# A change to a kernel

A Trainium2 kernel in Tile. Each change is traced through the code before it is run; then its result is given, and at the end why.

## The inputs

From the reference program:

~~~python
kernel_name = 'mk_cond_resid_d2_seqx_r2_6e4bb0'
_drawn_inputs = setup_inputs
def setup_inputs(seed: int=0):
    np.random.seed(seed)
    _w = jnp.asarray
    def _rec_inputs():
        import jax
        import jax.numpy as jnp
        _rk = jax.random.key(seed)
        x = -1.528e-05 + 0.9999 * jax.random.normal(jax.random.fold_in(_rk, 1), (128, 128, 512), jnp.float32)
        _lenS = 128 - jax.random.randint(jax.random.fold_in(_rk, 7), (128,), 0, max(1, 128 // 4) + 1, jnp.int32)
        _lenS2 = 128 - jax.random.randint(jax.random.fold_in(_rk, 8), (128,), 0, max(1, 128 // 4) + 1, jnp.int32)
        cond_1024 = -0.00608245 + 1.00131 * jax.random.normal(jax.random.fold_in(_rk, 11), (128, 512), jnp.float32)
        return (x, cond_1024)
    x, cond_1024 = _rec_inputs()
    def _L0_cond_setup():
        import jax, jax.numpy as jnp
        import numpy as np
        LATENT = 512
        key = jax.random.key(seed)
        k1, k2, k3, k4 = jax.random.split(key, 4)
        B, T, D = (64, 256, LATENT)
        h_t = jax.random.normal(k1, (B, D), dtype=jnp.float32)
        z = jax.random.normal(k2, (B, T, D), dtype=jnp.float32)
        bound = 1.0 / np.sqrt(2 * D)
        W = jax.random.uniform(k3, (D, 2 * D), minval=-bound, maxval=bound, dtype=jnp.float32)
        b = jax.random.uniform(k4, (D,), minval=-bound, maxval=bound, dtype=jnp.float32)
        alpha = jnp.full((D,), 0.1, dtype=jnp.float32)
        return {'h_t': h_t, 'z': z, 'W': W, 'b': b, 'alpha': alpha}
    _L0_cond_all = _L0_cond_setup()
    _L0_cond_in = {k: v for k, v in _L0_cond_all.items() if k in ('W', 'b', 'alpha')}
    del _L0_cond_all
    def _L1_cond_setup():
        import jax, jax.numpy as jnp
        import numpy as np
        N, T, D, H = (64, 256, 512, 512)
        key = jax.random.key(seed)
        k1, k2, k3, k4 = jax.random.split(key, 4)
        x = jax.random.normal(k1, (N, T, D), dtype=jnp.float32)
        h0 = jax.random.normal(k2, (N, H), dtype=jnp.float32)
        Wx = jax.random.normal(k3, (D, H), dtype=jnp.float32) / jnp.sqrt(jnp.float32(D))
        Wh = jax.random.normal(k4, (H, H), dtype=jnp.float32) / jnp.sqrt(jnp.float32(H))
        b = jnp.zeros((H,), dtype=jnp.float32)
        return {'x': x, 'h0': h0, 'Wx': Wx, 'Wh': Wh, 'b': b}
    _L1_cond_all = _L1_cond_setup()
    _L1_cond_in = {k: v for k, v in _L1_cond_all.items() if k in ('Wx', 'Wh', 'b')}
    del _L1_cond_all
    return {'x': x, 'cond_1024': cond_1024, 'L0_cond_W': _L0_cond_in['W'], 'L0_cond_b': _L0_cond_in['b'], 'L0_cond_alpha': _L0_cond_in['alpha'], 'L1_cond_Wx': _L1_cond_in['Wx'], 'L1_cond_Wh': _L1_cond_in['Wh'], 'L1_cond_b': _L1_cond_in['b']}
def setup_inputs(seed=0):
    import zlib
    import numpy as np
    out = dict(_drawn_inputs(seed))
    spreads = {'L0_cond_alpha': (0.10000000149011612, 0.6), 'L1_cond_b': (0.0, 0.1)}
    factors = {'L0_cond_b': 26.719}
    for name, (base, spread) in spreads.items():
        noise = np.random.default_rng([zlib.crc32(name.encode()), seed]).standard_normal(out[name].shape)
        drawn = base * np.exp(spread * noise) if base else spread * noise
        out[name] = jnp.asarray(drawn.astype(out[name].dtype))
    for name, factor in factors.items():
        out[name] = (out[name] * factor).astype(out[name].dtype)
    return out
~~~

## The kernel

This version passes the check below.

~~~python
from contextlib import ExitStack
import concourse.bass as bass
import concourse.tile as tile
from concourse import mybir
from concourse._compat import with_exitstack
F32 = mybir.dt.float32
AF = mybir.ActivationFunctionType
ALU = mybir.AluOpType
@with_exitstack
def kernel_body(
    ctx: ExitStack,
    tc: tile.TileContext,
    x: bass.AP,
    cond: bass.AP,
    w0: bass.AP,
    b0: bass.AP,
    alpha: bass.AP,
    wx1: bass.AP,
    wh1: bass.AP,
    b1: bass.AP,
    out: bass.AP,
):
    nc = tc.nc
    N, T, D = x.shape
    P = 128
    C = D // P
    Q = 4
    S = 32
    G = 4
    H = G // 2
    NG = T // G
    AHEAD = 2 * G
    LAG = 2 * G + 1
    assert N == P and D == Q * C * S and T % G == 0
    const = ctx.enter_context(tc.tile_pool(name="const", bufs=1))
    xpool = ctx.enter_context(tc.tile_pool(name="xpool", bufs=5))
    opool = ctx.enter_context(tc.tile_pool(name="opool", bufs=3))
    tpool = ctx.enter_context(tc.tile_pool(name="tpool", bufs=5))
    spool = ctx.enter_context(tc.tile_pool(name="spool", bufs=1))
    cpool = ctx.enter_context(tc.tile_pool(name="cpool", bufs=1))
    hpool = ctx.enter_context(tc.tile_pool(name="hpool", bufs=2))
    work = ctx.enter_context(tc.tile_pool(name="work", bufs=2))
    psum = ctx.enter_context(tc.tile_pool(name="psum", bufs=1, space=bass.MemoryType.PSUM))
    plan = []
    def at(time, fn, *args):
        plan.append((time, len(plan), fn, args))
    STATE, PRODUCT, DEEP = 3.57, 1.73, 1.56
    OUTER = 1, 5, 6, 3, 7, 2, 4
    def shares(t):
        g, k = divmod(t, G)
        if t < 5:
            return {3: [(0, 1, OUTER[5:6])], 4: [(0, 1, OUTER[6:])]}.get(t, [])
        said = (
            [(1, g - 2, OUTER[4:])], [(0, g + 1, OUTER[:4])],
            [(0, g + 1, OUTER[4:])], [(1, g - 1, OUTER[:4])],
        )[k]
        return [x for x in said if 0 <= x[1] < NG]
    start, clock = [], 24.3
    for t in range(T + LAG + 4):
        start.append(clock)
        layers = (t < T) + (t >= LAG)
        busy = STATE * layers + (STATE + 0.6 if t < G - 1 else 0.0)
        for layer, g, which in shares(t):
            busy += (DEEP if layer == 0 and g > 1 else PRODUCT) * len(which)
        clock += max(busy, STATE + (3.0 if t < T else 0.7))
    x_in = {}
    x_view = x.rearrange("(a i) t (q r) -> t q i a r", i=S, q=Q)
    o_view = out.rearrange("(a i) t (q r) -> t q i a r", i=S, q=Q)
    both = (nc.sync, nc.scalar)
    def load_x(t, engines=(nc.sync,)):
        x_in[t] = xpool.tile([P, C, P], F32, tag="x", name=f"x_{t}")
        for q in range(Q):
            engines[q % len(engines)].dma_start(out=x_in[t][q * S : (q + 1) * S], in_=x_view[t, q])
    def store(t, o):
        for q in range(Q):
            engine = both[q % 2] if t == T - 1 else nc.sync
            engine.dma_start(out=o_view[t, q], in_=o[q * S : (q + 1) * S])
    w_in = {}
    def load_w0(h, name):
        view = w0.rearrange("(a i) (h q r) -> h q i a r", i=S, h=2, q=Q)[h]
        tile_ = tpool.tile([P, C, G, P], F32, tag="T", name=f"{name}_in")
        w_in[name] = tile_.rearrange("p a m r -> p (a m) r")
        for q in range(Q):
            both[q % 2].dma_start(out=w_in[name][q * S : (q + 1) * S], in_=view[q])
    def load_w1(w, name):
        view = w.rearrange("(q c j) n -> q j c n", q=Q, c=C)
        tile_ = tpool.tile([P, C, G, P], F32, tag="T", name=f"{name}_in")
        w_in[name] = tile_.rearrange("p c m r -> p c (m r)")
        for q in range(Q):
            nc.sync.dma_start(out=w_in[name][q * S : (q + 1) * S], in_=view[q])
    rows = const.tile([S, 3, S], F32, tag="rows", name="rows")
    turned = const.tile([S, 3, S], F32, tag="turned", name="turned")
    per_feature = const.tile([P, 3, C], F32, tag="per_feature", name="per_feature")
    leak = const.tile([P, C], F32, tag="leak", name="leak")
    cond_in = work.tile([P, C, P], F32, tag="s", name="cond_in")
    condT = const.tile([P, C, P], F32, tag="condT", name="condT")
    def load_small():
        nc.gpsimd.memset(rows, 0.0)
        for i, v in enumerate((b0, alpha, b1)):
            nc.gpsimd.dma_start(
                out=rows[: Q * C, i], in_=v.rearrange("(a j) -> a j", j=S)
            )
        cond_view = cond.rearrange("(a i) (q r) -> q i a r", i=S, q=Q)
        for q in range(Q):
            nc.gpsimd.dma_start(out=cond_in[q * S : (q + 1) * S], in_=cond_view[q])
    def small_vectors():
        nc.vector.transpose(turned, rows)
        for q in range(Q):
            nc.vector.tensor_copy(
                per_feature[q * S : (q + 1) * S], turned[:, :, q * C : (q + 1) * C]
            )
        nc.vector.tensor_scalar(leak, per_feature[:, 1], -1.0, 1.0, ALU.mult, ALU.add)
    def from_natural(dst, src):
        nc.vector.transpose(
            dst.rearrange("p c (a i) -> p c a i", i=S), src.rearrange("p a (c j) -> p c a j", j=S)
        )
    def to_natural(dst, src):
        nc.vector.transpose(
            dst.rearrange("p a (c j) -> p c a j", j=S), src.rearrange("p c (a i) -> p c a i", i=S)
        )
    def transpose_w0(w_T, name, kc):
        nc.vector.transpose(
            w_T[:, kc].rearrange("p m (q i) -> p m q i", i=S),
            w_in[name].rearrange("p (q m) (c j) -> p c m q j", q=Q, j=S)[:, kc],
        )
    def permute_w1(w_P, name, kc):
        nc.scalar.copy(
            w_P[:, kc].rearrange("p m (q j) -> p m q j", q=Q),
            w_in[name][:, kc].rearrange("p (q m j) -> p m q j", q=Q, m=C),
        )
    PAIRS = {
        "left": {1: (0, 0), 2: (0, 1), 4: (1, 1)}, "right": {1: (0, 0), 2: (1, 0), 3: (1, 1)},
    }
    SUM = {5: 0, 6: 1, 7: 2, 3: 3}
    COMBINATION = {5: 0, 6: 1, 7: 2, 4: 3}
    def sums(eng, out, a, which):
        one, two, op = {
            5: (lambda: a(1, 0), lambda: a(1, 1), ALU.add),
            6: (lambda: out(0), lambda: a(0, 0), ALU.subtract),
            7: (lambda: a(0, 0), lambda: a(1, 0), ALU.subtract),
            3: (lambda: a(0, 1), lambda: out(1), ALU.subtract),
        }[which]
        eng.tensor_tensor(out(SUM[which]), one(), two(), op)
    def combinations(eng, out, b, which):
        one, two = {
            5: (lambda: b(0, 1), lambda: b(0, 0)),
            6: (lambda: b(1, 1), lambda: out(0)),
            7: (lambda: b(1, 1), lambda: b(0, 1)),
            4: (lambda: b(1, 0), lambda: out(1)),
        }[which]
        eng.tensor_tensor(out(COMBINATION[which]), one(), two(), ALU.subtract)
    banks = {}
    def bank(tag, name):
        banks[tag] = psum.tile([P, 4, P], F32, tag=tag, name=f"{tag}_{name}")
    class Layer:
        X, V, V2 = "B0", "B1", "A1"
        def __init__(self, name):
            self.name = name
            self.S, self.kept, self.pre, self.state = {}, {}, {}, {}
            self.w = const.tile([P, C, C, P], F32, tag=f"w{name}", name=f"w{name}")
            self.wh = const.tile([P, C, C, P], F32, tag=f"wh{name}", name=f"wh{name}")
            self.wc = const.tile([P, 4, 2, 2, P], F32, tag=f"wc{name}", name=f"wc{name}")
        def block(self, k, n):
            return self.w[:, 2 * k : 2 * k + 2, 2 * n : 2 * n + 2, :]
        def combine_weights(self, which, eng):
            combinations(eng, lambda j: self.wc[:, j], self.block, which)
        def act(self, g, i, k):
            return ring[g][:, 2 * k : 2 * k + 2, H * i : H * i + H, :]
        def add_up(self, g, which):
            if which == 5:
                self.S[g] = spool.tile(
                    [P, 4, 2, H, P], F32, tag=f"s{self.name}", name=f"s{self.name}_{g}"
                )
            sums(nc.gpsimd, lambda j: self.S[g][:, j], lambda i, k: self.act(g, i, k), which)
        def left(self, g, i):
            return self.S[g][:, SUM[i]] if i in SUM else self.act(g, *PAIRS["left"][i])
        def right(self, i):
            return self.wc[:, COMBINATION[i]] if i in COMBINATION else self.block(*PAIRS["right"][i])
        def multiply(self, g, i, tag, first):
            if first:
                bank(tag, f"{self.name}_{g}_{i}")
            ps = banks[tag].rearrange("p (m h) b -> p m (h b)", m=2)
            a, w = self.left(g, i), self.right(i)
            for m in range(2):
                for c in range(2):
                    nc.tensor.matmul(
                        ps[:, m], w[:, c, m, :], a[:, c],
                        start=first and m == 0 and c == 0, stop=c == 1, skip_group_check=True,
                    )
        def evacuate(self, dst, tag, half):
            for m in range(2):
                f = 2 * half + m
                nc.scalar.activation(
                    dst[:, 2 * m : 2 * m + 2], banks[tag][:, 2 * m : 2 * m + 2], AF.Identity,
                    bias=per_feature[:, 2, f : f + 1],
                )
        def keep(self, g, i, tag, half):
            s = spool.tile([P, 4, P], F32, tag=f"k{self.name}_{i}", name=f"k{self.name}_{g}_{i}")
            self.evacuate(s, tag, half)
            self.kept[i] = s
        def result(self, g, i, half):
            self.pre[g, i, half] = cpool.tile(
                [P, 4, P], F32, tag=f"c{self.name}_{i}{half}", name=f"c{self.name}_{g}_{i}{half}"
            )
            return self.pre[g, i, half]
        def add(self, g, i, half, tag, kept):
            nc.vector.tensor_tensor(self.result(g, i, half), banks[tag], self.kept[kept], ALU.add)
        def last(self, g, tag):
            self.evacuate(self.result(g, 1, 0), tag, 0)
        def products(self, g, which, time):
            X, V, V2 = self.X, self.V, self.V2
            plan_of = {
                1: (X, True, self.keep, (g, "p1", X, 0)),
                5: (V, True, self.keep, (g, "p5", V, 1)),
                6: (X, False, self.keep, (g, "u2", X, 1)),
                3: (V, False, self.add, (g, 0, 1, V, "u2")),
                7: (X, False, self.add, (g, 1, 1, X, "p5")),
                2: (V2, True, self.add, (g, 0, 0, V2, "p1")),
                4: (X, False, self.last, (g, X)),
            }
            for i in which:
                tag, first, fn, args = plan_of[i]
                at(time, self.multiply, g, i, tag, first)
                time += PRODUCT
                at(time + 0.05, fn, *args)
            return time
        def from_inputs(self, t, half):
            g, k = divmod(t, G)
            return self.pre[g, k // H, half][:, k % H :: H]
        def state_bank(self, t, half):
            self.state[t, half] = psum.tile(
                [P, 2, P], F32, tag=f"r{half}{self.name}", name=f"r{half}{self.name}_{t}"
            )
            return self.state[t, half]
        def seed(self, t, half):
            nc.scalar.copy(self.state_bank(t, half), self.from_inputs(t, half))
        def state_product(self, t, half, h):
            alone = (t, half) not in self.state
            ps = self.state_bank(t, half) if alone else self.state[t, half]
            for m in range(2):
                for c in range(C):
                    nc.tensor.matmul(
                        ps[:, m], self.wh[:, c, 2 * half + m, :], h[t - 1][:, c],
                        start=alone and m == 0 and c == 0, stop=c == C - 1, skip_group_check=True,
                    )
    INNER = 1, 2, 6, 3, 7, 4, 5
    class DeepLayer(Layer):
        X, V, V2 = "A0", "B0", "B0"
        def __init__(self, name):
            super().__init__(name)
            self.wi = const.tile([P, 2, 4, 4, P], F32, tag=f"wi{name}", name=f"wi{name}")
            self.inner, self.parts = {}, {}
        def combine_inner(self, kind, which, eng):
            out = self.wi[:, kind]
            if kind == 0:
                w = self.w.rearrange("p (k a) (n b) f -> p a b k n f", a=2, b=2)
                out = out.rearrange("p (k n) j f -> p j k n f", k=2)
                combinations(eng, lambda j: out[:, j], lambda a, b: w[:, a, b], which)
            else:
                combinations(eng, lambda j: out[:, :, j], lambda a, b: self.wc[:, :, a, b], which)
        def add_up_inner(self, g, kind, which, eng):
            if kind == 0 and which == 5:
                self.inner[g] = spool.tile([P, 2, 4, 4, P], F32, tag="inner", name=f"inner_{g}")
            out = self.inner[g][:, kind]
            if kind == 0:
                x = ring[g].rearrange("p (k a) (i b) n -> p b a i k n", a=2, b=2)
                out = out.rearrange("p (i k) j n -> p j i k n", i=2)
                sums(eng, lambda j: out[:, j], lambda b, a: x[:, b, a], which)
            else:
                sums(eng, lambda j: out[:, :, j], lambda b, a: self.S[g][:, :, a, b], which)
        def left_inner(self, g, outer, i):
            if outer in SUM:
                if i in SUM:
                    return self.inner[g][:, 1, SUM[outer], SUM[i]]
                b, a = PAIRS["left"][i]
                return self.S[g][:, SUM[outer], a, b]
            row, col = PAIRS["left"][outer]
            if i in SUM:
                return self.inner[g][:, 0, 2 * row + col, SUM[i]]
            b, a = PAIRS["left"][i]
            return ring[g][:, 2 * col + a, 2 * row + b]
        def right_inner(self, outer, i):
            if outer in COMBINATION:
                o = COMBINATION[outer]
                if i in COMBINATION:
                    return self.wi[:, 1, o, COMBINATION[i]]
                return self.wc[(slice(None), o) + PAIRS["right"][i]]
            k, n = PAIRS["right"][outer]
            if i in COMBINATION:
                return self.wi[:, 0, 2 * k + n, COMBINATION[i]]
            a, b = PAIRS["right"][i]
            return self.w[:, 2 * k + a, 2 * n + b]
        def multiply_deep(self, g, outer, tag, first):
            for n, i in enumerate(INNER):
                part, place = divmod(n, 4)
                if first and place == 0:
                    bank(f"{tag}{part}", f"{self.name}_{g}_{outer}")
                nc.tensor.matmul(
                    banks[f"{tag}{part}"][:, place], self.right_inner(outer, i),
                    self.left_inner(g, outer, i),
                    start=first and place == 0, stop=True, skip_group_check=True,
                )
        def halves(self, tag, other):
            return ((banks[f"{tag}0"], other[:, 0:4]), (banks[f"{tag}1"][:, 0:3], other[:, 4:7]))
        def keep_deep(self, g, i, tag):
            self.kept[i] = spool.tile([P, 7, P], F32, tag=f"k{self.name}_{i}", name=f"k{self.name}_{g}_{i}")
            for ps, s in self.halves(tag, self.kept[i]):
                nc.scalar.copy(s, ps)
        def part(self, g, i, half, fresh):
            if fresh:
                self.parts[g, i] = cpool.tile(
                    [P, 2, 7, P], F32, tag=f"c{self.name}_{i}", name=f"c{self.name}_{g}_{i}"
                )
            return self.parts[g, i][:, half]
        def add_deep(self, g, i, half, tag, kept):
            c = self.part(g, i, half, half == 1)
            k = self.kept[kept]
            for (ps, out), (_, s) in zip(self.halves(tag, c), self.halves(tag, k)):
                nc.vector.tensor_tensor(out, ps, s, ALU.add)
        def last_deep(self, g, tag):
            for ps, out in self.halves(tag, self.part(g, 1, 0, False)):
                nc.scalar.copy(out, ps)
        def products_deep(self, g, which, time):
            plan_of = {
                1: ("A", True, self.keep_deep, (g, "p1", "A")),
                5: ("B", True, self.keep_deep, (g, "p5", "B")),
                6: ("A", False, self.keep_deep, (g, "u2", "A")),
                3: ("B", False, self.add_deep, (g, 0, 1, "B", "u2")),
                7: ("A", False, self.add_deep, (g, 1, 1, "A", "p5")),
                2: ("B", True, self.add_deep, (g, 0, 0, "B", "p1")),
                4: ("A", False, self.last_deep, (g, "A")),
            }
            for i in which:
                tag, first, fn, args = plan_of[i]
                at(time, self.multiply_deep, g, i, tag, first)
                time += DEEP
                at(time + 0.05, fn, *args)
            return time
        def evacuate(self, dst, tag, half):
            nc.scalar.copy(dst, banks[tag])
        def result(self, g, i, half):
            return self.part(g, i, half, half == 1)[:, 0:4]
        def gather(self, t, eng):
            g, k = divmod(t, G)
            c = self.parts[g, k // H]
            if k % H == 0:
                p1_p5 = c[:, :, 0:7:6]
                eng.tensor_tensor(c[:, :, 2:4], c[:, :, 2:4], p1_p5, ALU.add)
            else:
                eng.tensor_tensor(c[:, :, 4], c[:, :, 4], c[:, :, 2], ALU.add)
        def bank_of(self, t):
            self.state[t] = psum.tile([P, 2, 4, P], F32, tag="ra", name=f"ra_{t}")
            return self.state[t][:, :, 0:2]
        def seed_deep(self, t):
            g, k = divmod(t, G)
            c = self.parts[g, k // H]
            out = self.bank_of(t)
            if g == 1:
                nc.scalar.copy(out, c[:, :, k % H : 4 : H])
            elif k % H == 0:
                nc.vector.tensor_tensor(out, c[:, :, 0:3:2], c[:, :, 1:4:2], ALU.add)
            else:
                u3 = c[:, :, 4:5].broadcast_to([P, 2, 2, P])
                nc.vector.tensor_tensor(out, c[:, :, 5:7], u3, ALU.add)
        def state_product(self, t, half, h):
            for m in range(2):
                for c in range(C):
                    nc.tensor.matmul(
                        self.state[t][:, half, m], self.wh[:, c, 2 * half + m, :], h[t - 1][:, c],
                        start=False, stop=c == C - 1, skip_group_check=True,
                    )
        def input_product(self, t):
            g, k = divmod(t, G)
            ps = self.bank_of(t)
            for c in range(C):
                for m in range(C):
                    nc.tensor.matmul(
                        ps[:, m // 2, m % 2], self.w[:, c, m, :], ring[g][:, c, k],
                        start=c == 0 and m % 2 == 0, stop=False, skip_group_check=True,
                    )
    L0, L1 = DeepLayer("a"), Layer("b")
    ring = {}
    h0, h1, s0 = {-1: condT}, {-1: condT}, {}
    two = (slice(0, 2), slice(2, 4))
    def prepare_x(t):
        g, k = divmod(t, G)
        if k == 0:
            ring[g] = tpool.tile([P, C, G, P], F32, tag="T", name=f"T_{g}")
        from_natural(ring[g][:, :, k, :], x_in.pop(t))
    def at_of(t):
        g, k = divmod(t, G)
        return ring[g][:, :, k]
    def gate0(t, i):
        if i == 0:
            s0[t] = work.tile([P, C, P], F32, tag="s", name=f"s_{t}")
            h0[t] = hpool.tile([P, C, P], F32, tag="h0", name=f"h0_{t}")
        for m in range(2):
            f = 2 * i + m
            nc.scalar.activation(
                s0[t][:, f], L0.state[t][:, i, m], AF.Sigmoid, bias=per_feature[:, 0, f : f + 1]
            )
    def mix0(t, i):
        s = s0[t]
        nc.vector.tensor_tensor(s[:, two[i]], s[:, two[i]], at_of(t)[:, two[i]], ALU.mult)
        for m in (2 * i, 2 * i + 1):
            nc.vector.scalar_tensor_tensor(
                s[:, m], h0[t - 1][:, m], leak[:, m : m + 1], s[:, m], ALU.mult, ALU.add
            )
    def tanh0(t, i):
        nc.scalar.activation(h0[t][:, two[i]], s0[t][:, two[i]], AF.Tanh)
    def residual(t, i, h):
        r = at_of(t)[:, two[i]]
        nc.gpsimd.tensor_tensor(r, r, h[t][:, two[i]], ALU.add)
    def tanh1(t, i):
        if i == 0:
            h1[t] = hpool.tile([P, C, P], F32, tag="h1", name=f"h1_{t}")
        ps = L1.state.pop((t, i))
        if t == 0:
            first = work.tile([P, 2, P], F32, tag="first", name=f"first_{i}")
            nc.vector.tensor_tensor(first, ps, L1.from_inputs(t, i), ALU.add)
            ps = first
        nc.scalar.activation(h1[t][:, two[i]], ps, AF.Tanh)
    def finish(t):
        o = opool.tile([P, C, P], F32, tag="o", name=f"o_{t}")
        to_natural(o, at_of(t))
        store(t, o)
    at(0.0, load_small)
    at(0.1, load_w0, 1, "wz")
    at(0.2, load_x, 0, both)
    for n, t in enumerate((4, 5, 6, 7)):
        at(0.3 + 0.01 * n, load_x, t, (both[t % 2],))
    at(0.4, load_w0, 0, "wh0")
    at(0.5, load_x, 1)
    at(12.5, small_vectors)
    at(9.5, prepare_x, 0)
    at(9.51, load_x, 2)
    for kc in range(C):
        at(10.0 + 0.6 * kc, transpose_w0, L0.w, "wz", kc)
    at(11.9, L0.input_product, 0)
    for t, time in ((4, 12.6), (5, 13.3), (6, 14.7), (7, 15.4)):
        at(time, prepare_x, t)
    for i, time in ((5, 14.0), (6, 16.1), (7, 16.8), (4, 17.5)):
        at(time, L0.combine_weights, i, nc.vector)
    for i, time in ((5, 16.2), (6, 17.4), (3, 18.7), (7, 20.0)):
        at(time, L0.add_up, 1, i)
    L0.products(1, OUTER[:1], 14.4)
    L0.products(1, OUTER[1:5], 17.4)
    at(18.2, from_natural, condT, cond_in)
    for kc in range(C):
        at(18.9 + 0.6 * kc, transpose_w0, L0.wh, "wh0", kc)
    at(start[0] + 1.0, prepare_x, 1)
    at(start[0] + 1.01, load_x, 3)
    at(start[0] + 1.02, load_w1, wx1, "wx")
    at(start[0] + 1.03, load_w1, wh1, "wh1")
    at(start[1] + 1.0, prepare_x, 2)
    at(start[2] + 1.0, prepare_x, 3)
    for kc in range(C):
        at(start[3] + 5.0 + 0.5 * kc, permute_w1, L1.w, "wx", kc)
        at(start[4] + 5.0 + 0.5 * kc, permute_w1, L1.wh, "wh1", kc)
    for n, i in enumerate((5, 6, 7, 4)):
        at(start[1] + 1.3 * n, L0.combine_inner, 0, i, nc.gpsimd)
        at(start[2] + 1.3 * n, L0.combine_inner, 1, i, nc.gpsimd)
        at(start[5] + 1.3 * n, L1.combine_weights, i, nc.gpsimd)
    for t in range(T + LAG):
        g, k = divmod(t, G)
        now = start[t]
        if AHEAD <= t + AHEAD < T:
            at(now + 0.01, load_x, t + AHEAD)
        if t < T:
            for i in range(2):
                end = now + STATE * (1 + i) / 2
                at(now + STATE * i / 2, L0.state_product, t, i, h0)
                at(end + 0.05, gate0, t, i)
                at(end + 0.5, mix0, t, i)
                at(end + 1.75, tanh0, t, i)
                at(end + 2.3, residual, t, i, h0)
            if G <= t + 1 < T:
                if t + 1 >= 2 * G:
                    at(now + 1.0, L0.gather, t + 1, nc.vector)
                at(start[G] - 0.9 if t == G - 1 else end + 1.74, L0.seed_deep, t + 1)
            now += STATE
        if t < G - 1:
            at(now + 0.6, L0.input_product, t + 1)
            now += STATE
        u = t - LAG
        if u >= 0:
            for i in range(2):
                end = now + STATE * (1 + i) / 2
                at(now + STATE * i / 2, L1.state_product, u, i, h1)
                at(end + 0.05, tanh1, u, i)
                if u + 1 < T:
                    at(end + 0.5 if (u + 1) % G else now + STATE + 2 * PRODUCT + 0.1, L1.seed, u + 1, i)
                at(end + 0.6, residual, u, i, h1)
            at(end + 1.4, finish, u)
            now += STATE
        for layer, group, which in shares(t):
            if layer == 1:
                now = L1.products(group, which, now)
            elif group == 1:
                now = L0.products(group, which, now)
            else:
                now = L0.products_deep(group, which, now)
        if t < G:
            at((start[2] + 1.1, start[3] + 0.5, start[3] + 1.2, start[3] + 4.5)[t], prepare_x, t + AHEAD)
        elif t + AHEAD < T:
            at(max(start[t] + 2 * STATE + 1.5, 0.3 * start[t] + 0.7 * start[t + 1]), prepare_x, t + AHEAD)
        if k == 0 and t > 0:
            a, b = start[t], start[t + 1]
            at_ = lambda f: a + f * (b - a)
            if g + 1 < NG:
                for i, f in ((5, 0.0), (6, 0.12), (3, 0.4), (7, 0.5)):
                    at(at_(f), L0.add_up, g + 1, i)
                for i, f in ((5, 0.5), (6, 0.56), (3, 0.62), (7, 0.68)):
                    at(at_(f), L0.add_up_inner, g + 1, 0, i, nc.vector)
                for i, time in ((5, at_(0.85)), (6, at_(0.92)), (3, b + 0.01), (7, b + 0.02)):
                    at(time, L0.add_up_inner, g + 1, 1, i, nc.vector)
            if 0 <= g - 1 < NG:
                for n, i in enumerate((5, 6, 3, 7)):
                    one, after = start[t + 1 + n // 2], start[t + 2 + n // 2]
                    at(one + (0.04, 0.55)[n % 2] * (after - one), L1.add_up, g - 1, i)
    with tc.manual_schedule():
        for _, _, fn, args in sorted(plan, key=lambda p: p[:2]):
            fn(*args)
_INS = [
    "x", "cond_1024", "L0_cond_W", "L0_cond_b", "L0_cond_alpha",
    "L1_cond_Wx", "L1_cond_Wh", "L1_cond_b",
]
_OUTS = [((128, 128, 512), "float32")]
def kernel(**inputs):
    import numpy as _np
    import concourse.bacc as _bacc
    import concourse.tile as _tile
    from concourse import mybir as _mybir
    from concourse.bass_utils import run_bass_kernel_spmd as _run
    nc = _bacc.Bacc("TRN2", target_bir_lowering=False, num_devices=1)
    arrays, args = {}, []
    for name in _INS:
        a = _np.ascontiguousarray(inputs[name])
        arrays[f"in_{name}_dram"] = a
        args.append(nc.dram_tensor(f"in_{name}_dram", a.shape, _mybir.dt.from_np(a.dtype), kind="ExternalInput").ap())
    for i, (shape, dtype) in enumerate(_OUTS):
        dt = _mybir.dt.from_np(_np.dtype(dtype))
        args.append(nc.dram_tensor(f"out_{i}_dram", shape, dt, kind="ExternalOutput").ap())
    with _tile.TileContext(nc) as tc:
        kernel_body(tc, *args)
    r = _run(nc, [arrays], core_ids=[0])
    got = tuple(r.results[0][f"out_{i}_dram"] for i in range(len(_OUTS)))
    return got[0]
~~~

## The check

Each version is built for the chip and then run in the instruction-level simulator with its race detector on. The run must end, and the outputs must be finite and agree with the reference within bounds. A version can fail by a data race, a semaphore race, a deadlock, NaN or inf, wrong values, a read of memory that it has not written, or a refusal by the build. The simulator fills memory that was never written with NaN and refuses most reads of bytes that still belong to an earlier tile. Tile gives a tile its slot at its first write; tiles of one tag take their slots in the order in which the code first writes them, while other ready work may be reordered; a deadlock over slots is found when the kernel is built.

## Change 1, to the kernel above

~~~diff
--- before.py
+++ after.py
@@ -340,14 +340,10 @@
             nc.scalar.copy(dst, banks[tag])
         def result(self, g, i, half):
             return self.part(g, i, half, half == 1)[:, 0:4]
-        def gather(self, t, eng):
-            g, k = divmod(t, G)
-            c = self.parts[g, k // H]
-            if k % H == 0:
-                p1_p5 = c[:, :, 0:7:6]
-                eng.tensor_tensor(c[:, :, 2:4], c[:, :, 2:4], p1_p5, ALU.add)
-            else:
-                eng.tensor_tensor(c[:, :, 4], c[:, :, 4], c[:, :, 2], ALU.add)
+        def gather(self, g, i, eng):
+            c = self.parts[g, i]
+            eng.tensor_tensor(c[:, :, 2:4], c[:, :, 2:4], c[:, :, 0:7:6], ALU.add)
+            eng.tensor_tensor(c[:, :, 4], c[:, :, 4], c[:, :, 2], ALU.add)
         def bank_of(self, t):
             self.state[t] = psum.tile([P, 2, 4, P], F32, tag="ra", name=f"ra_{t}")
             return self.state[t][:, :, 0:2]
@@ -475,8 +471,6 @@
                 at(end + 1.75, tanh0, t, i)
                 at(end + 2.3, residual, t, i, h0)
             if G <= t + 1 < T:
-                if t + 1 >= 2 * G:
-                    at(now + 1.0, L0.gather, t + 1, nc.vector)
                 at(start[G] - 0.9 if t == G - 1 else end + 1.74, L0.seed_deep, t + 1)
             now += STATE
         if t < G - 1:
@@ -491,7 +485,7 @@
                 if u + 1 < T:
                     at(end + 0.5 if (u + 1) % G else now + STATE + 2 * PRODUCT + 0.1, L1.seed, u + 1, i)
                 at(end + 0.6, residual, u, i, h1)
-            at(end + 1.4, finish, u)
+            at(start[t + 1] + 0.6 if u + 1 < T else end + 1.4, finish, u)
             now += STATE
         for layer, group, which in shares(t):
             if layer == 1:
@@ -503,16 +497,18 @@
         if t < G:
             at((start[2] + 1.1, start[3] + 0.5, start[3] + 1.2, start[3] + 4.5)[t], prepare_x, t + AHEAD)
         elif t + AHEAD < T:
-            at(max(start[t] + 2 * STATE + 1.5, 0.3 * start[t] + 0.7 * start[t + 1]), prepare_x, t + AHEAD)
+            at(start[t + 1] + 0.7, prepare_x, t + AHEAD)
+        if k == G - 1 and 2 <= g + 1 < NG:
+            for i in range(2):
+                at(start[t] + 6.2 + i, L0.gather, g + 1, i, nc.vector)
         if k == 0 and t > 0:
             a, b = start[t], start[t + 1]
-            at_ = lambda f: a + f * (b - a)
             if g + 1 < NG:
-                for i, f in ((5, 0.0), (6, 0.12), (3, 0.4), (7, 0.5)):
-                    at(at_(f), L0.add_up, g + 1, i)
-                for i, f in ((5, 0.5), (6, 0.56), (3, 0.62), (7, 0.68)):
-                    at(at_(f), L0.add_up_inner, g + 1, 0, i, nc.vector)
-                for i, time in ((5, at_(0.85)), (6, at_(0.92)), (3, b + 0.01), (7, b + 0.02)):
+                for i, time in ((5, 0.8), (6, 0.9), (3, 4.8), (7, 8.4)):
+                    at(a + time, L0.add_up, g + 1, i)
+                for i, time in ((5, 6.0), (6, 6.7), (3, 7.4), (7, 9.6)):
+                    at(a + time, L0.add_up_inner, g + 1, 0, i, nc.vector)
+                for i, time in ((5, a + 11.4), (6, a + 12.0), (3, b + 5.9), (7, b + 6.6)):
                     at(time, L0.add_up_inner, g + 1, 1, i, nc.vector)
             if 0 <= g - 1 < NG:
                 for n, i in enumerate((5, 6, 3, 7)):
~~~

### Trace

1. Hunks in order.
 - `gather(self, g, i, eng)`: one call now does both adds on `c = self.parts[g, i]` (tags `ca_0`, `ca_1` of cpool, [P, 2, 7, P]), places 2:4 and then 4.
 - The per-step `L0.gather, t + 1` at `now + 1.0` is removed.
 - `finish` moves to `start[t + 1] + 0.6`; touches ring tiles (tag T, 5 slots) and the `o` tiles.
 - `prepare_x` for t + 8 moves to `start[t + 1] + 0.7`; touches x tiles and the ring.
 - New gathers at `start[t] + 6.2 + i` when `k == G - 1`.
 - `add_up` and both kinds of `add_up_inner` move to fixed offsets from a and b; touches `S` (tag `sa`, 1 slot) and `inner` (tag `inner`, 1 slot).

2. The plan is sorted by time and traced in that order, and dependencies come from the traced order. A reader planned before its writer therefore reads the old contents, with only a write-after-read edge to the later write. Each moved call thus needs its planned time compared with its readers'.

3. The new gather's operands: `c[:, :, 2:4]` and `c[:, :, 0:7:6]` both have shape [P, 2, 2, P] (places 0 and 6). All are fp32 SBUF on VectorE, starting at partition 0. The second add reads place 2 after the first wrote it, on the same engine; Tile tracks that read-after-write. Merging changes no arithmetic: place 2 becomes p6 + p1, place 3 becomes p3 + p5, place 4 becomes p7 + p6 + p1. In `seed_deep` the even case reads places 0 to 3 and the odd case 4 to 6, so the even case does not mind place 4 being updated early. The operands are legal.

4. Does the gather come before its first seed? For t = 7, k = 3, g = 1: the gathers for (2, 0) and (2, 1) are at start[7] + 6.2 and + 7.2. `seed_deep(8)` is planned at `end + 1.74`, with end = start[7] + 3.57, so at start[7] + 5.31. The seed precedes the gather.
 It computes `c[:, :, 0:3:2]` + `c[:, :, 1:4:2]`, which is p1 + p2 and p6 + p3 instead of p1 + p6 + p3 + p5. Step 8 would get a finite but wrong input product in half its features. The same holds at t = 11, 15, ..., 123, since both offsets are fixed. The seed for t = 9 is at start[8] + 5.31, after the gather, and is right, as is the seed for t = 10. This is a certain wrong-value fault, unless something earlier stops the run.

5. `finish` and slots. With t = 12: `prepare_x(20)` opens ring[5], at start[13] + 0.7. The T tag also carries the four weight inputs, but in steady state the fifth older tile is ring[0], last read by `finish(3)`, u = 12 - 9 = 3, at start[13] + 0.6. The reader is traced first.
 Its producer, `residual(3)` on layer 1, is at most at start[12] + 7.14 + 0.6, and start[13] is at least 8.76 + start[12] there (two layers plus three products give 12.33). At t = 130, with only layer 1, the residual is at start + 4.17 and finish at least at start + 4.87. The last, u = 127, keeps `end + 1.4`. No slot cycle appears.

6. `prepare_x` against `add_up`. For k = 0, `add_up(g + 1)` which 5 is at a + 0.8 and reads all steps of half 1, x up to 4g + 7. That one is prepared by the trip t = 4g - 1 at start[4g] + 0.7 = a + 0.7. It is traced before, by 0.1. For t = 4, group 2 is x 8 to 11, prepared by the `t < G` list at latest start[3] + 4.5. The x loads are at start[t] + 0.01, before their use, with five x slots. This closes.

7. The sums for inner products, steady trip t = 12, g = 3: b = start[13], and the layer 0 and layer 1 state products put `now` at b + 7.14. Step 12 lasts 12.33, so kind 1 items are at a + 11.4 = b - 0.93, a + 12.0 = b - 0.33, b + 5.9 and b + 6.6. Outer 1 multiplies at b + 7.14 and outer 5 at b + 8.70. All writers are before. For t = 8, the step lasts 3.57 + 5.19 = 8.76, so the first two are at b + 2.64 and b + 3.24; `u = 0` at t = 9 gives now = b + 7.14. Good.

8. First trip, t = 4, g = 1, filling group 2. Step 4 has one layer and `shares(4)` = one product of group 1: busy = 3.57 + 1.73 = 5.30. The floor is 3.57 + 3.0 = 6.57, so b = a + 6.57.
 At t = 5, u = -4, so layer 1 adds nothing: `now` is b + 3.57 when `products_deep(2, (1, 5, 6, 3), now)` is planned. Outer 1 is at b + 3.57, outer 5 at b + 5.13, outer 6 at b + 6.69.
 Kind 0 writers: a + 9.6 = b + 3.03 at the latest, before outer 1. Kind 1 writers: which 5 at a + 11.4 = b + 4.83, which 6 at a + 12.0 = b + 5.43, which 3 at b + 5.9, which 7 at b + 6.6.

9. What does outer 5 read at b + 5.13? `left_inner` with outer in SUM and i in SUM returns `self.inner[g][:, 1, SUM[outer], SUM[i]]`. INNER runs 1, 2, 6, 3, 7, 4, 5. For i = 6 this is `inner[2][:, 1, 0, 1]`, first written by which 6 at b + 5.43; for i = 3 place 3, written at b + 5.9; for i = 7 place 2, at b + 6.6. Only place 0 is written by then.
 Could older data be there? `inner` is a one-slot tag and group 2 is its first tile, since `g + 1` starts at 2. No line wrote those bytes before. The tile already has its slot from the kind 0 writes, and the matmul is planned before these later writes, so nothing delays it until them. TensorE reads never-written SBUF, which the simulator holds as NaN.

10. Slot release of `S` and `inner` otherwise: products of group g end in step 4g - 2, before the new writes of step 4g. `S[2]` is complete at a + 8.4, before kind 1 starts. No cycle.

11. Ranking. The matmul in step 5 that reads unwritten `inner[2]` places is certain and comes before `seed_deep(8)` in step 7, whose missing gather would give wrong finite values. The unwritten read is met first. The same fault would show as NaN in the kept p5 if the simulator let it through, so the neighbouring class is NaN. The forecast is a read of memory never written.

Verdict before the run: it reads memory that it has not written, or goes out of bounds (chance of passing: 2 in 100).

### Result

The version read memory that it had not written, or went out of bounds.

~~~text
RuntimeError: Attempt to read data for sbuf tensor inner_2_523 (id: 56) accessed memory that's uninitialized
~~~

## Trying a fix

Step 9 found it: inner_2_523 (id: 56) is inner[2], whose kind 1 sums are traced after outer 5 reads them. All four must precede start[5] + 5.13. Step 4's late gather also needs mending: it must precede seed_deep at start[t] + 5.31.

~~~diff
--- before.py
+++ after.py
@@ -501,5 +501,5 @@
         if k == G - 1 and 2 <= g + 1 < NG:
             for i in range(2):
-                at(start[t] + 6.2 + i, L0.gather, g + 1, i, nc.vector)
+                at(start[t] + 1.0 + i, L0.gather, g + 1, i, nc.vector)
         if k == 0 and t > 0:
             a, b = start[t], start[t + 1]
@@ -509,5 +509,5 @@
                 for i, time in ((5, 6.0), (6, 6.7), (3, 7.4), (7, 9.6)):
                     at(a + time, L0.add_up_inner, g + 1, 0, i, nc.vector)
-                for i, time in ((5, a + 11.4), (6, a + 12.0), (3, b + 5.9), (7, b + 6.6)):
+                for i, time in ((5, a + 10.2), (6, a + 10.8), (3, b + 4.4), (7, b + 4.9)):
                     at(time, L0.add_up_inner, g + 1, 1, i, nc.vector)
             if 0 <= g - 1 < NG:
~~~

On the first trip the kind 1 sums fall at b + 3.63, 4.23, 4.4 and 4.9, before outer 5 at b + 5.13 and after S is complete at a + 8.4. The gathers at start[t] + 1.0 and + 2.0 follow last_deep at + 0.05 and precede the seed at + 5.31. No tile or slot is added. The remaining risk is a missed order among the other moved calls, whose planned times all close on recount. Chance of passing: 93 in 100.

The patched version passed the check.

The pass confirms both edits together; neither was run alone, and the patched version was not run on a chip. The patch cures both faults. It gives up the change's late places for every group's kind 1 sums and for both gathers. The cause's "whose kind 1 sums are traced after" is too wide: which 5, at b + 4.83, came before. Of the gathers, `i` = 0 must precede that seed; `i` = 1 feeds `seed_deep(10)`.

## Why change 1 failed

The deciding rule comes from the code: calls run in sorted plan order, so a read placed ahead of its write cannot be made to wait for it. Previously the last kind 1 sum was at `b + 0.02`.

The second fault follows the same rule, but its places already hold products, so a seed ahead of its gather reads finite, incomplete sums. The gather at `now + 1.0` had protected it.

A run on a chip would be harmed too: those matmuls would take whatever bytes SBUF held (not run).

The trace in hindsight. Steps 8 and 9 decided the verdict, and both hold. One sentence of step 10 is too wide: group 1's products do not end in step 4g - 2, since `shares(3)` and `shares(4)` put its outers 2 and 4 in steps 3 and 4. Neither is in `SUM`, so neither reads `S[1]`, and step 10's conclusion stands.

The second fault, in step 4, stays not run because the simulator stopped earlier. By the code it is real, and the patched version does not have it.

The patched version moves the kind 1 sums in every group, so its pass does not test step 7's clearing of the later groups at their old times.

To carry over. When offsets scaled by a step's length become fixed times in a hand-ordered plan, recompute writer and reader times for the shortest early steps, before the second layer starts, as well as for a steady step.
